# A change to a kernel

A Trainium2 kernel in Tile for eight cores. Each change is traced through the code before it is run; then its result is given, and at the end why.

## The inputs

From the reference program:

~~~python
kernel_name = 'mk_adj_preln_d4_adj_r2_9ab509'
~~~

The reference program's inputs, by name, type and shape, before any split over the cores:

~~~text
x: bfloat16 [128, 128, 256]
adj: bfloat16 [128, 128, 128]
L0_gnn_W1: bfloat16 [512, 256]
L0_gnn_b1: bfloat16 [512]
L0_gnn_gamma: bfloat16 [512]
L0_gnn_beta: bfloat16 [512]
L0_gnn_W2: bfloat16 [256, 512]
L0_gnn_b2: bfloat16 [256]
L1_gnn_W: bfloat16 [256, 256]
L1_gnn_b: bfloat16 [256]
L2_gnn_w: bfloat16 [256, 256]
L2_gnn_a: bfloat16 [256]
L3_gnn_W1: bfloat16 [256, 256]
L3_gnn_b1: bfloat16 [256]
L3_gnn_W2: bfloat16 [256, 256]
L3_gnn_b2: bfloat16 [256]
L3_gnn_W3: bfloat16 [256, 256]
L3_gnn_b3: bfloat16 [256]
~~~

## The kernel

This version passes the check below.

~~~python
from concourse import mybir
import concourse.bass as bass
A = mybir.AluOpType
F = mybir.ActivationFunctionType
BF = mybir.dt.bfloat16
FP = mybir.dt.float32
G = 4
NB = 4
EPS = 1e-5
def input_shard_spec():
    return {
        "x": (("core_a", "core_b", "hbm"), None, None),
        "adj": (("core_a", "core_b", "hbm"), None, None),
    }
class K:
    def __init__(self, tc, ins, outs, cp, sb, ps):
        self.tc, self.ins, self.outs = tc, ins, outs
        self.nc = tc.nc
        self.cp, self.sb, self.ps = cp, sb, ps
        self.last = {}
        self.n = 0
    MERGE = {"l0h": "h", "l1h": "h", "l2h": "h", "l3h": "h", "l1t": "t", "l2t": "t", "l0aT": "aT", "l1aT": "aT",
             "l2aT": "aT", "l3aT": "aT", "XU": "XT", "s2_": "sup", "s3_": "sup"}
    BUFS = {"h": 4, "t": 2, "aT": 4, "XT": 3, "sup": 3, "adjn": 4, "xn": 4, "adjT": 4, "A1T": 4, "A2": 3, "xb": 2,
            "rT": 2, "sq": 2, "z": 2, "th": 2, "tt": 2, "uu": 2, "ee": 2, "AT": 3, "H": 2, "HT": 2, "dd": 2, "HD": 2,
            "x1": 2, "xh": 2, "x2": 3, "x3": 2, "xc": 2, "o": 3}
    def st(self, shape, dt, name, pool=None):
        if pool is not None:
            return pool.tile(shape, dt, name=name)
        base = name.rstrip("0123456789")
        base = {"x": name[:2], "s": name[:-1], "A1T": "A1T", "A": "A2", "rs": name[:-1]}.get(base, base)
        tag = self.MERGE.get(base, base)
        return self.sb.tile(shape, dt, name=name, tag=tag, bufs=self.BUFS.get(tag, 4))
    def pt(self, shape=(128, 512), dt=FP):
        self.n += 1
        t = self.ps.tile(list(shape), dt, name=f"p{self.n}", tag="bank")
        return t
    def mm(self, tile, out, lhsT, rhs, start=True, stop=True):
        i = self.nc.tensor.matmul(out, lhsT, rhs, start=start, stop=stop)
        self.chain(tile, i)
    def tr(self, tile, out, in_):
        i = self.nc.tensor.transpose(out, in_, self.ident[:])
        self.chain(tile, i)
    def chain(self, tile, i):
        prev = self.last.get(id(tile))
        if prev is not None:
            self.tc.add_manual_dep(
                i.ins, prev.ins.name,
                mybir.DependencyInfo(mybir.DependencyClass.NoSync, mybir.DependencyReason.DATA),
                reason="bank order")
        self.last[id(tile)] = i
        self.keep = getattr(self, "keep", [])
        self.keep.append(tile)
    def load_batch(self, b):
        nc = self.nc
        adjn = self.st([128, G, 128], BF, f"adjn{b}")
        nc.sync.dma_start(out=adjn[:], in_=self.ins["adj"][b * G:(b + 1) * G].rearrange("g c e -> c g e"))
        xn = self.st([128, G, 256], BF, f"xn{b}")
        nc.sync.dma_start(out=xn[:], in_=self.ins["x"][b * G:(b + 1) * G].rearrange("g c d -> c g d"))
        return adjn, xn
    def consts(self):
        nc, cp, ins = self.nc, self.cp, self.ins
        v, a, g = nc.vector, nc.scalar, nc.gpsimd
        st = lambda s, d, n: self.st(s, d, n, cp)
        q = nc.scalar
        w1n = st([128, 4, 256], BF, "w1n")
        q.dma_start(out=w1n[:], in_=ins["L0_gnn_W1"][:, :].rearrange("(k p) d -> p k d", p=128))
        rows = st([16, 128], BF, "rows")
        for nm, lo, n in (("L0_gnn_b1", 0, 4), ("L0_gnn_gamma", 4, 4), ("L0_gnn_beta", 8, 4), ("L3_gnn_b1", 12, 2), ("L3_gnn_b2", 14, 2)):
            q.dma_start(out=rows[lo:lo + n, :], in_=ins[nm][:].rearrange("(k p) -> k p", p=128))
        w2n = st([128, 2, 512], BF, "w2n")
        q.dma_start(out=w2n[:], in_=ins["L0_gnn_W2"][:, :].rearrange("(k p) d -> p k d", p=128))
        def bload(nm):
            t = st([128, 256], BF, nm + "b")
            q.dma_start(out=t[:], in_=ins[nm][:].partition_broadcast(128))
            return t
        self.b2b = bload("L0_gnn_b2")
        def wload(nm):
            t = st([128, 2, 256], BF, nm)
            q.dma_start(out=t[:], in_=ins[nm][:, :].rearrange("(k p) d -> p k d", p=128))
            return t
        self.W_1 = wload("L1_gnn_W")
        b4 = st([4, 256], BF, "b4")
        q.dma_start(out=b4[:], in_=ins["L1_gnn_b"][:].partition_broadcast(4))
        self.w_2 = wload("L2_gnn_w")
        ab = bload("L2_gnn_a")
        self.W3 = [wload(f"L3_gnn_W{i}") for i in (1, 2, 3)]
        self.b3b = bload("L3_gnn_b3")
        identf = st([128, 128], FP, "identf")
        g.memset(identf[:], 1.0)
        g.affine_select(out=identf[:], in_=identf[:], pattern=[[1, 128]], compare_op=A.is_equal, fill=0.0, base=0, channel_multiplier=-1)
        self.ident = st([128, 128], BF, "ident")
        v.tensor_copy(self.ident[:], identf[:])
        self.ident4 = st([128, G, 128], BF, "ident4")
        for i in range(G):
            v.tensor_copy(self.ident4[:, i, :], self.ident[:])
        self.ones = st([128, 128], BF, "ones")
        v.memset(self.ones[:], 1.0)
        self.mhalf = st([128, G], FP, "mhalf")
        g.memset(self.mhalf[:], -0.5)
        self.sel8 = st([8, G, 128], BF, "sel8")
        s2 = st([8, G], FP, "sel2")
        v.tensor_tensor(s2[:], identf[0:8, 0:4], identf[0:8, 4:8], A.add)
        for i in range(G):
            v.tensor_scalar(self.sel8[:, i, :], self.ones[0:8, :], s2[:, i:i + 1], None, A.mult)
        self.bsel = st([4, G, 256], BF, "bsel")
        for i in range(G):
            v.tensor_scalar(self.bsel[:, i, :], b4[:], identf[0:4, i:i + 1], None, A.mult)
        pr = self.pt([128, 16], BF)
        i = nc.tensor.transpose(pr[:], rows[:], self.ident[0:16, 0:16])
        self.chain(pr, i)
        self.cols = st([128, 16], FP, "cols")
        v.tensor_copy(self.cols[:], pr[:])
        cols = self.cols
        self.W1T = st([128, 2, 512], BF, "W1T")
        for dc in range(2):
            p = self.pt([128, 512], BF)
            for hc in range(4):
                self.tr(p, p[:, hc * 128:(hc + 1) * 128], w1n[:, hc, dc * 128:(dc + 1) * 128])
            a.activation(self.W1T[:, dc, :], p[:], F.Copy)
        W2T = st([128, 4, 256], BF, "W2T")
        for hp in range(2):
            p = self.pt([128, 2, 256], BF)
            for k in range(2):
                for oc in range(2):
                    hc = hp * 2 + k
                    self.tr(p, p[:, k, oc * 128:(oc + 1) * 128], w2n[:, oc, hc * 128:(hc + 1) * 128])
            a.activation(W2T[:, hp * 2:hp * 2 + 2, :], p[:], F.Copy)
        gb = st([128, 4, 128], BF, "gb")
        bb = st([128, 4, 128], BF, "bb")
        for hc in range(4):
            v.tensor_scalar(gb[:, hc, :], self.ones[:], cols[:, 4 + hc:5 + hc], 1.0 / 512, A.mult, A.mult)
            v.tensor_scalar(bb[:, hc, :], self.ones[:], cols[:, 8 + hc:9 + hc], None, A.mult)
        p = self.pt([128, 2, 256])
        for hc in range(4):
            self.mm(p, p[:, 0, :], gb[:, hc, :], W2T[:, hc, :], start=hc == 0, stop=hc == 3)
        for hc in range(4):
            self.mm(p, p[:, 1, :], bb[:, hc, :], W2T[:, hc, :], start=hc == 0, stop=hc == 3)
        cm = st([128, 256], FP, "cm")
        v.tensor_copy(cm[:], p[:, 0, :])
        self.v0 = st([128, 256], FP, "v0")
        v.tensor_copy(self.v0[:], p[:, 1, :])
        self.W2c = st([128, 4, 256], BF, "W2c")
        for hc in range(4):
            v.scalar_tensor_tensor(self.W2c[:, hc, :], W2T[:, hc, :], cols[:, 4 + hc:5 + hc], cm[:], A.mult, A.subtract)
        wac = st([128, 2], FP, "wac")
        scr = st([128, 256], BF, "wascr")
        for k in range(2):
            v.tensor_tensor_reduce(scr[:], self.w_2[:, k, :], ab[:], op0=A.mult, op1=A.add, scale=1.0, scalar=0.0, accum_out=wac[:, k:k + 1])
        hi = st([128, 2], BF, "wahi")
        lo = st([128, 2], FP, "walo")
        hif = st([128, 2], FP, "wahif")
        v.tensor_copy(hi[:], wac[:])
        v.tensor_copy(hif[:], hi[:])
        v.tensor_tensor(lo[:], wac[:], hif[:], A.subtract)
        p = self.pt([128, 2, 128])
        for k in range(2):
            dh = st([128, 2, 128], BF, f"wad{k}")
            v.tensor_scalar(dh[:, 0, :], self.ident[:], hif[:, k:k + 1], None, A.mult)
            v.tensor_scalar(dh[:, 1, :], self.ident[:], lo[:, k:k + 1], None, A.mult)
            self.mm(p, p[:, k, :], self.ones[:], dh[:, 0, :], start=True, stop=False)
            self.mm(p, p[:, k, :], self.ones[:], dh[:, 1, :], start=False, stop=True)
        self.wab = st([128, 256], FP, "wab")
        v.tensor_copy(self.wab[:], p[:].rearrange("p a b -> p (a b)"))
    def ln(self, b, tag, x, extra=None, on_act=False):
        nc = self.nc
        v, a, g = nc.vector, nc.scalar, nc.gpsimd
        s6 = self.st([128, G, 6], FP, f"{tag}s6{b}")
        mv = self.st([128, G, 2], FP, f"{tag}mv{b}")
        for i in range(G):
            v.bn_stats(s6[:, i, :], x[:, i, :])
            v.bn_aggr(mv[:, i, :], s6[:, i, :])
        ve = self.st([128, G], FP, f"{tag}ve{b}")
        v.tensor_scalar(ve[:], mv[:, :, 1], EPS, None, A.add)
        rs = self.st([128, G], FP, f"{tag}rs{b}")
        g.tensor_tensor(rs[:], ve[:], self.mhalf[:], A.pow)
        if extra is not None:
            rs2 = self.st([128, G], FP, f"{tag}rx{b}")
            g.tensor_tensor(rs2[:], rs[:], extra[:], A.mult)
            rs = rs2
        nm = self.st([128, G], FP, f"{tag}nm{b}")
        v.scalar_tensor_tensor(nm[:], mv[:, :, 0], -1.0, rs[:], A.mult, A.mult)
        h = self.st([128, G, 256], BF, f"{tag}h{b}")
        if on_act:
            for i in range(G):
                a.activation(h[:, i, :], x[:, i, :], F.Relu, bias=nm[:, i:i + 1], scale=rs[:, i:i + 1])
        else:
            t = self.st([128, G, 256], BF, f"{tag}t{b}")
            for i in range(G):
                v.tensor_scalar(t[:, i, :], x[:, i, :], rs[:, i:i + 1], nm[:, i:i + 1], A.mult, A.add)
            v.tensor_scalar(h[:], t[:], 0.0, None, A.max)
        return h
    def left(self, b, tag, h, adjm):
        a = self.nc.scalar
        aT = self.st([128, 2, G * 128], BF, f"{tag}aT{b}")
        for dc in range(2):
            p = self.pt([128, G, 128])
            for i in range(G):
                self.mm(p, p[:, i, :], h[:, i, dc * 128:(dc + 1) * 128], adjm[:, i, :])
            a.activation(aT[:, dc, :], p[:].rearrange("p g n -> p (g n)"), F.Copy)
        return aT
    def batch(self, b, adjn, xn):
        nc = self.nc
        v, a, g = nc.vector, nc.scalar, nc.gpsimd
        st, pt, mm = self.st, self.pt, self.mm
        one = self.ones[:, 0:1]
        p = pt([128, G, 128], BF)
        for i in range(G):
            self.tr(p, p[:, i, :], adjn[:, i, :])
        adjT = st([128, G, 128], BF, f"adjT{b}")
        a.activation(adjT[:], p[:], F.Copy)
        H = st([128, G, 128], BF, f"H{b}")
        v.tensor_scalar(H[:], adjn[:], 0.0, None, A.not_equal)
        HT = st([128, G, 128], BF, f"HT{b}")
        v.tensor_scalar(HT[:], adjT[:], 0.0, None, A.not_equal)
        A1T = st([128, G, 128], BF, f"A1T{b}")
        v.tensor_tensor(A1T[:], HT[:], self.ident4[:], A.max)
        p = pt([128, 16])
        for i in range(G):
            mm(p, p[:, i:i + 1], H[:, i, :], one)
            mm(p, p[:, 4 + i:5 + i], HT[:, i, :], adjT[:, i, 0:1])
            mm(p, p[:, 8 + i:9 + i], A1T[:, i, :], one)
            mm(p, p[:, 12 + i:13 + i], adjT[:, i, :], one)
        sst = st([128, 16], FP, f"sst{b}")
        v.tensor_copy(sst[:], p[:])
        rc = st([128, 8], FP, f"rc{b}")
        v.tensor_scalar(rc[:], sst[:, 0:8], 2e-38, None, A.max)
        rr = st([128, 8], FP, f"rr{b}")
        v.reciprocal(rr[:], rc[:])
        Dn = st([128, G], FP, f"Dn{b}")
        v.scalar_tensor_tensor(Dn[:], sst[:, 4:8], 0.0, rr[:, 4:8], A.is_gt, A.mult)
        dinv = st([128, G], FP, f"dinv{b}")
        g.tensor_tensor(dinv[:], sst[:, 8:12], self.mhalf[:], A.pow)
        sd = st([128, G], BF, f"sd{b}")
        g.tensor_tensor(sd[:], sst[:, 8:12], dinv[:], A.mult)
        dd = st([128, G, 128], BF, f"dd{b}")
        for i in range(G):
            v.tensor_scalar(dd[:, i, :], self.ident[:], Dn[:, i:i + 1], None, A.mult)
        p = pt([128, G, 128])
        for i in range(G):
            mm(p, p[:, i, :], H[:, i, :], dd[:, i, :])
        HD = st([128, G, 128], BF, f"HD{b}")
        for i in range(G):
            a.activation(HD[:, i, :], p[:, i, :], F.Copy, scale=rr[:, i:i + 1])
        p = pt([128, G, 128])
        for i in range(G):
            mm(p, p[:, i, :], HT[:, i, :], HD[:, i, :])
        A2 = st([128, G, 128], BF, f"A2{b}")
        a.activation(A2[:], p[:], F.Copy)
        p = pt([4, 128])
        mm(p, p[:], sd[:], self.ident[:])
        sdT = st([4, 128], BF, f"sdT{b}")
        v.tensor_copy(sdT[:], p[:])
        h = self.ln(b, "l0", xn, on_act=True)
        xh = st([128, G, 256], BF, f"xh{b}")
        xb = st([128, G, 256], BF, f"xb{b}")
        for i in range(G):
            g.tensor_tensor(xb[:, i, :], xn[:, i, :], self.b2b[:], A.add)
        g.tensor_tensor(xh[:], xb[:], h[:], A.add)
        aT = self.left(b, "l0", h, A2)
        rT = st([128, 4, 512], BF, f"rT{b}")
        sq = st([128, 4, 512], BF, f"sq{b}")
        for hc in range(4):
            p = pt()
            for dc in range(2):
                mm(p, p[:], self.W1T[:, dc, hc * 128:(hc + 1) * 128], aT[:, dc, :], start=dc == 0, stop=dc == 1)
            a.activation(rT[:, hc, :], p[:], F.Relu, bias=self.cols[:, hc:hc + 1])
            if hc % 2:
                v.tensor_tensor(sq[:, hc, :], rT[:, hc, :], rT[:, hc, :], A.mult)
            else:
                g.tensor_tensor(sq[:, hc, :], rT[:, hc, :], rT[:, hc, :], A.mult)
        pz = []
        for j in range(2):
            p = pt([128, 2, 256])
            for k in range(2):
                i = 2 * j + k
                for hc in range(4):
                    mm(p, p[:, k, :], rT[:, hc, i * 128:(i + 1) * 128], self.W2c[:, hc, :], start=hc == 0, stop=hc == 3)
            pz.append(p)
        ps = pt([128, 8])
        for i in range(G):
            for hc in range(4):
                mm(ps, ps[:, i:i + 1], rT[:, hc, i * 128:(i + 1) * 128], one, start=hc == 0, stop=hc == 3)
        for i in range(G):
            for hc in range(4):
                mm(ps, ps[:, 4 + i:5 + i], sq[:, hc, i * 128:(i + 1) * 128], one, start=hc == 0, stop=hc == 3)
        ms = st([128, 8], FP, f"ms{b}")
        v.tensor_scalar(ms[:], ps[:], 1.0 / 512, None, A.mult)
        m2 = st([128, G], FP, f"m2{b}")
        v.tensor_tensor(m2[:], ms[:, 0:4], ms[:, 0:4], A.mult)
        va = st([128, G], FP, f"va{b}")
        v.tensor_tensor(va[:], ms[:, 4:8], m2[:], A.subtract)
        vb = st([128, G], FP, f"vb{b}")
        v.tensor_scalar(vb[:], va[:], 0.0, EPS, A.max, A.add)
        rs2 = st([128, G], FP, f"rs2{b}")
        g.tensor_tensor(rs2[:], vb[:], self.mhalf[:], A.pow)
        z = st([128, G, 256], BF, f"z{b}")
        for i in range(G):
            v.scalar_tensor_tensor(z[:, i, :], pz[i // 2][:, i % 2, :], rs2[:, i:i + 1], self.v0[:], A.mult, A.add)
        x1 = st([128, G, 256], BF, f"x1{b}")
        for j in range(2):
            p = pt([128, 2, 256])
            for k in range(2):
                mm(p, p[:, k, :], A2[:, 2 * j + k, :], z[:, 2 * j + k, :])
            v.tensor_tensor(x1[:, 2 * j:2 * j + 2, :], p[:], xh[:, 2 * j:2 * j + 2, :], A.add)
        h = self.ln(b, "l1", x1, extra=dinv)
        aT = self.left(b, "l1", h, A1T)
        th = st([128, G, 256], BF, f"th{b}")
        x2 = st([128, G, 256], BF, f"x2{b}")
        for j in range(2):
            p = pt([128, 2, 256])
            for k in range(2):
                i = 2 * j + k
                mm(p, p[:, k, :], sdT[:], self.bsel[:, i, :], start=True, stop=False)
                for dc in range(2):
                    mm(p, p[:, k, :], aT[:, dc, i * 128:(i + 1) * 128], self.W_1[:, dc, :], start=False, stop=dc == 1)
                a.activation(th[:, i, :], p[:, k, :], F.Tanh, scale=dinv[:, i:i + 1])
            v.tensor_tensor(x2[:, 2 * j:2 * j + 2, :], x1[:, 2 * j:2 * j + 2, :], th[:, 2 * j:2 * j + 2, :], A.add)
        h = self.ln(b, "l2", x2)
        s4 = st([128, G], FP, f"s4{b}")
        for i in range(G):
            scr = st([128, 256], BF, f"scr{b}")
            v.tensor_tensor_reduce(scr[:], h[:, i, :], self.wab[:], op0=A.mult, op1=A.add, scale=1.0, scalar=0.0, accum_out=s4[:, i:i + 1])
        s8 = st([128, 8], BF, f"s8{b}")
        v.tensor_copy(s8[:, 0:4], s4[:])
        v.tensor_tensor(s8[:, 4:8], s4[:], s8[:, 0:4], A.subtract)
        p = pt([8, 128])
        mm(p, p[:], s8[:], self.ident[:])
        sT = st([8, 128], BF, f"sT{b}")
        v.tensor_copy(sT[:], p[:])
        p = pt([128, G, 128])
        for i in range(G):
            mm(p, p[:, i, :], self.sel8[:, i, :], sT[:], start=True, stop=False)
            mm(p, p[:, i, :], sT[:], self.sel8[:, i, :], start=False, stop=True)
        tt = st([128, G, 128], FP, f"tt{b}")
        a.activation(tt[:], p[:], F.Tanh, scale=0.125)
        uu = st([128, G, 128], FP, f"uu{b}")
        v.scalar_tensor_tensor(uu[:], tt[:], 0.1, tt[:], A.mult, A.max)
        ee = st([128, G, 128], BF, f"ee{b}")
        a.activation(ee[:], uu[:], F.Exp, scale=8.0)
        AT = st([128, G, 128], BF, f"AT{b}")
        v.tensor_tensor(AT[:], ee[:], adjT[:], A.mult)
        p = pt([128, G])
        for i in range(G):
            mm(p, p[:, i:i + 1], AT[:, i, :], one)
        r1 = st([128, G], FP, f"r1{b}")
        v.reciprocal(r1[:], p[:])
        ra = st([128, G], FP, f"ra{b}")
        v.tensor_tensor(ra[:], r1[:], sst[:, 12:16], A.mult)
        aT = self.left(b, "l2", h, AT)
        x3 = st([128, G, 256], BF, f"x3{b}")
        for j in range(2):
            p = pt([128, 2, 256])
            for k in range(2):
                i = 2 * j + k
                for dc in range(2):
                    mm(p, p[:, k, :], aT[:, dc, i * 128:(i + 1) * 128], self.w_2[:, dc, :], start=dc == 0, stop=dc == 1)
                v.scalar_tensor_tensor(x3[:, i, :], p[:, k, :], ra[:, i:i + 1], x2[:, i, :], A.mult, A.add)
        h = self.ln(b, "l3", x3, on_act=True)
        xc = st([128, G, 256], BF, f"xc{b}")
        for i in range(G):
            g.tensor_tensor(xc[:, i, :], x3[:, i, :], self.b3b[:], A.add)
        aT = self.left(b, "l3", h, adjT)
        XT = st([128, 2, G * 128], BF, f"XT{b}")
        for hc in range(2):
            p = pt()
            for dc in range(2):
                mm(p, p[:], self.W3[0][:, dc, hc * 128:(hc + 1) * 128], aT[:, dc, :], start=dc == 0, stop=dc == 1)
            a.activation(XT[:, hc, :], p[:], F.Relu, bias=self.cols[:, 12 + hc:13 + hc])
        sup = self.support(b, "s2", XT, self.W3[1])
        XT = st([128, 2, G * 128], BF, f"XU{b}")
        for hc in range(2):
            p = pt([128, G, 128])
            for i in range(G):
                mm(p, p[:, i, :], sup[:, i, hc * 128:(hc + 1) * 128], adjT[:, i, :])
            a.activation(XT[:, hc, :], p[:].rearrange("p g n -> p (g n)"), F.Relu, bias=self.cols[:, 14 + hc:15 + hc])
        sup = self.support(b, "s3", XT, self.W3[2])
        o = st([128, G, 256], BF, f"o{b}")
        for j in range(2):
            p = pt([128, 2, 256])
            for k in range(2):
                mm(p, p[:, k, :], adjT[:, 2 * j + k, :], sup[:, 2 * j + k, :])
            v.tensor_tensor(o[:, 2 * j:2 * j + 2, :], p[:], xc[:, 2 * j:2 * j + 2, :], A.add)
        return o
    def support(self, b, tag, XT, W):
        sup = self.st([128, G, 256], BF, f"{tag}_{b}")
        for j in range(2):
            p = self.pt([128, 2, 256])
            for k in range(2):
                i = 2 * j + k
                for hc in range(2):
                    self.mm(p, p[:, k, :], XT[:, hc, i * 128:(i + 1) * 128], W[:, hc, :], start=hc == 0, stop=hc == 1)
            self.nc.scalar.activation(sup[:, 2 * j:2 * j + 2, :], p[:], F.Copy)
        return sup
    def gather(self, b, o, ep):
        tc, nc = self.tc, self.nc
        every = ep.tile([128, 8, G * 256], BF, name=f"every{b}", tag="every", bufs=2)
        with tc.collective(replica_groups=[list(range(8))], shared_outs=[every[:]], sems=1) as cc:
            (recv,) = cc.sems
            inc = cc.remote_dma_broadcast_einops(every[:], o[:].rearrange("p g d -> p (g d)"), remote_sem=recv, repeat="R p f -> S p R f")
            cc.wait_inc(recv, inc, acquire=[every[:]])
        ov = self.outs[0][:, :, :].rearrange("(r q) c d -> c r q d", r=8)
        for r in range(8):
            nc.sync.dma_start(out=ov[:, r, b * G:(b + 1) * G, :], in_=every[:, r, :].rearrange("p (g d) -> p g d", g=G))
def kernel(tc, ins, outs):
    with (
        tc.sbuf_pool(name="cp", bufs=1) as cp,
        tc.sbuf_pool(name="io", bufs=1) as io,
        tc.sbuf_pool(name="sb", bufs=1) as sb,
        tc.tile_pool(name="ps", bufs=8, space=bass.MemoryType.PSUM) as ps,
    ):
        k = K(tc, ins, outs, cp, sb, ps)
        loads = [k.load_batch(0)]
        k.consts()
        loads += [k.load_batch(b) for b in range(1, NB)]
        for b in range(NB):
            o = k.batch(b, *loads[b])
            k.gather(b, o, io)
~~~

## The check

Each version is built for the chip and then run in the instruction-level simulator with its race detector on. The run must end, and the outputs must be finite and agree with the reference within bounds. A version can fail by a data race, a semaphore race, a deadlock, NaN or inf, wrong values, a read of memory that it has not written, or a refusal by the build. The simulator fills memory that was never written with NaN and refuses most reads of bytes that still belong to an earlier tile. Tile gives a tile its slot at its first write; tiles of one tag take their slots in the order in which the code first writes them, while other ready work may be reordered; a deadlock over slots is found when the kernel is built.

## Change 1, to the kernel above

~~~diff
--- before.py
+++ after.py
@@ -19,21 +19,19 @@
         self.cp, self.sb, self.ps = cp, sb, ps
         self.last = {}
         self.n = 0
-    MERGE = {"l0h": "h", "l1h": "h", "l2h": "h", "l3h": "h", "l1t": "t", "l2t": "t", "l0aT": "aT", "l1aT": "aT",
-             "l2aT": "aT", "l3aT": "aT", "XU": "XT", "s2_": "sup", "s3_": "sup"}
-    BUFS = {"h": 4, "t": 2, "aT": 4, "XT": 3, "sup": 3, "adjn": 4, "xn": 4, "adjT": 4, "A1T": 4, "A2": 3, "xb": 2,
-            "rT": 2, "sq": 2, "z": 2, "th": 2, "tt": 2, "uu": 2, "ee": 2, "AT": 3, "H": 2, "HT": 2, "dd": 2, "HD": 2,
-            "x1": 2, "xh": 2, "x2": 3, "x3": 2, "xc": 2, "o": 3}
+        self.cur = 3
+    RING = {"xn", "xb", "xh", "x1", "x2", "x3", "xc", "th", "z", "tt", "uu", "o", "l0h", "l1h", "l2h", "l3h",
+            "l1t", "l2t", "l0aT", "l1aT", "l2aT", "l3aT", "XT", "XU", "s2_", "s3_"}
     def st(self, shape, dt, name, pool=None):
         if pool is not None:
             return pool.tile(shape, dt, name=name)
-        base = name.rstrip("0123456789")
-        base = {"x": name[:2], "s": name[:-1], "A1T": "A1T", "A": "A2", "rs": name[:-1]}.get(base, base)
-        tag = self.MERGE.get(base, base)
-        return self.sb.tile(shape, dt, name=name, tag=tag, bufs=self.BUFS.get(tag, 4))
+        base, b = name[:-1], name[-1]
+        if base in self.RING:
+            return self.sb.tile(shape, dt, name=name, tag=f"ring{b}", bufs=8)
+        return self.sb.tile(shape, dt, name=name, tag=name)
     def pt(self, shape=(128, 512), dt=FP):
         self.n += 1
-        t = self.ps.tile(list(shape), dt, name=f"p{self.n}", tag="bank")
+        t = self.ps.tile(list(shape), dt, name=f"p{self.n}", tag=f"bank{self.cur}")
         return t
     def mm(self, tile, out, lhsT, rhs, start=True, stop=True):
         i = self.nc.tensor.matmul(out, lhsT, rhs, start=start, stop=stop)
@@ -58,18 +56,33 @@
         xn = self.st([128, G, 256], BF, f"xn{b}")
         nc.sync.dma_start(out=xn[:], in_=self.ins["x"][b * G:(b + 1) * G].rearrange("g c d -> c g d"))
         return adjn, xn
-    def consts(self):
+    def early(self):
+        nc, cp = self.nc, self.cp
+        v, g = nc.vector, nc.gpsimd
+        st = lambda s, d, n: self.st(s, d, n, cp)
+        identf = self.identf = st([128, 128], FP, "identf")
+        g.memset(identf[:], 1.0)
+        g.affine_select(out=identf[:], in_=identf[:], pattern=[[1, 128]], compare_op=A.is_equal, fill=0.0, base=0, channel_multiplier=-1)
+        self.ident = st([128, 128], BF, "ident")
+        v.tensor_copy(self.ident[:], identf[:])
+        self.ident4 = st([128, G, 128], BF, "ident4")
+        for i in range(G):
+            v.tensor_copy(self.ident4[:, i, :], self.ident[:])
+        self.ones = st([128, 128], BF, "ones")
+        v.memset(self.ones[:], 1.0)
+        self.mhalf = st([128, G], FP, "mhalf")
+        g.memset(self.mhalf[:], -0.5)
+    def load_consts(self):
         nc, cp, ins = self.nc, self.cp, self.ins
-        v, a, g = nc.vector, nc.scalar, nc.gpsimd
         st = lambda s, d, n: self.st(s, d, n, cp)
         q = nc.scalar
-        w1n = st([128, 4, 256], BF, "w1n")
-        q.dma_start(out=w1n[:], in_=ins["L0_gnn_W1"][:, :].rearrange("(k p) d -> p k d", p=128))
-        rows = st([16, 128], BF, "rows")
+        self.w1n = st([128, 4, 256], BF, "w1n")
+        q.dma_start(out=self.w1n[:], in_=ins["L0_gnn_W1"][:, :].rearrange("(k p) d -> p k d", p=128))
+        self.rows = st([16, 128], BF, "rows")
         for nm, lo, n in (("L0_gnn_b1", 0, 4), ("L0_gnn_gamma", 4, 4), ("L0_gnn_beta", 8, 4), ("L3_gnn_b1", 12, 2), ("L3_gnn_b2", 14, 2)):
-            q.dma_start(out=rows[lo:lo + n, :], in_=ins[nm][:].rearrange("(k p) -> k p", p=128))
-        w2n = st([128, 2, 512], BF, "w2n")
-        q.dma_start(out=w2n[:], in_=ins["L0_gnn_W2"][:, :].rearrange("(k p) d -> p k d", p=128))
+            q.dma_start(out=self.rows[lo:lo + n, :], in_=ins[nm][:].rearrange("(k p) -> k p", p=128))
+        self.w2n = st([128, 2, 512], BF, "w2n")
+        q.dma_start(out=self.w2n[:], in_=ins["L0_gnn_W2"][:, :].rearrange("(k p) d -> p k d", p=128))
         def bload(nm):
             t = st([128, 256], BF, nm + "b")
             q.dma_start(out=t[:], in_=ins[nm][:].partition_broadcast(128))
@@ -80,24 +93,18 @@
             q.dma_start(out=t[:], in_=ins[nm][:, :].rearrange("(k p) d -> p k d", p=128))
             return t
         self.W_1 = wload("L1_gnn_W")
-        b4 = st([4, 256], BF, "b4")
-        q.dma_start(out=b4[:], in_=ins["L1_gnn_b"][:].partition_broadcast(4))
+        self.b4 = st([4, 256], BF, "b4")
+        q.dma_start(out=self.b4[:], in_=ins["L1_gnn_b"][:].partition_broadcast(4))
         self.w_2 = wload("L2_gnn_w")
-        ab = bload("L2_gnn_a")
+        self.ab = bload("L2_gnn_a")
         self.W3 = [wload(f"L3_gnn_W{i}") for i in (1, 2, 3)]
         self.b3b = bload("L3_gnn_b3")
-        identf = st([128, 128], FP, "identf")
-        g.memset(identf[:], 1.0)
-        g.affine_select(out=identf[:], in_=identf[:], pattern=[[1, 128]], compare_op=A.is_equal, fill=0.0, base=0, channel_multiplier=-1)
-        self.ident = st([128, 128], BF, "ident")
-        v.tensor_copy(self.ident[:], identf[:])
-        self.ident4 = st([128, G, 128], BF, "ident4")
-        for i in range(G):
-            v.tensor_copy(self.ident4[:, i, :], self.ident[:])
-        self.ones = st([128, 128], BF, "ones")
-        v.memset(self.ones[:], 1.0)
-        self.mhalf = st([128, G], FP, "mhalf")
-        g.memset(self.mhalf[:], -0.5)
+    def consts(self):
+        nc, cp, ins = self.nc, self.cp, self.ins
+        v, a, g = nc.vector, nc.scalar, nc.gpsimd
+        st = lambda s, d, n: self.st(s, d, n, cp)
+        w1n, w2n, rows, b4, ab = self.w1n, self.w2n, self.rows, self.b4, self.ab
+        identf = self.identf
         self.sel8 = st([8, G, 128], BF, "sel8")
         s2 = st([8, G], FP, "sel2")
         v.tensor_tensor(s2[:], identf[0:8, 0:4], identf[0:8, 4:8], A.add)
@@ -203,6 +210,7 @@
         nc = self.nc
         v, a, g = nc.vector, nc.scalar, nc.gpsimd
         st, pt, mm = self.st, self.pt, self.mm
+        self.cur = b
         one = self.ones[:, 0:1]
         p = pt([128, G, 128], BF)
         for i in range(G):
@@ -252,6 +260,7 @@
         sdT = st([4, 128], BF, f"sdT{b}")
         v.tensor_copy(sdT[:], p[:])
         h = self.ln(b, "l0", xn, on_act=True)
+        yield
         xh = st([128, G, 256], BF, f"xh{b}")
         xb = st([128, G, 256], BF, f"xb{b}")
         for i in range(G):
@@ -269,6 +278,15 @@
                 v.tensor_tensor(sq[:, hc, :], rT[:, hc, :], rT[:, hc, :], A.mult)
             else:
                 g.tensor_tensor(sq[:, hc, :], rT[:, hc, :], rT[:, hc, :], A.mult)
+        ps = pt([128, 8])
+        for i in range(G):
+            for hc in range(4):
+                mm(ps, ps[:, i:i + 1], rT[:, hc, i * 128:(i + 1) * 128], one, start=hc == 0, stop=hc == 3)
+        for i in range(G):
+            for hc in range(4):
+                mm(ps, ps[:, 4 + i:5 + i], sq[:, hc, i * 128:(i + 1) * 128], one, start=hc == 0, stop=hc == 3)
+        ms = st([128, 8], FP, f"ms{b}")
+        v.tensor_scalar(ms[:], ps[:], 1.0 / 512, None, A.mult)
         pz = []
         for j in range(2):
             p = pt([128, 2, 256])
@@ -277,15 +295,6 @@
                 for hc in range(4):
                     mm(p, p[:, k, :], rT[:, hc, i * 128:(i + 1) * 128], self.W2c[:, hc, :], start=hc == 0, stop=hc == 3)
             pz.append(p)
-        ps = pt([128, 8])
-        for i in range(G):
-            for hc in range(4):
-                mm(ps, ps[:, i:i + 1], rT[:, hc, i * 128:(i + 1) * 128], one, start=hc == 0, stop=hc == 3)
-        for i in range(G):
-            for hc in range(4):
-                mm(ps, ps[:, 4 + i:5 + i], sq[:, hc, i * 128:(i + 1) * 128], one, start=hc == 0, stop=hc == 3)
-        ms = st([128, 8], FP, f"ms{b}")
-        v.tensor_scalar(ms[:], ps[:], 1.0 / 512, None, A.mult)
         m2 = st([128, G], FP, f"m2{b}")
         v.tensor_tensor(m2[:], ms[:, 0:4], ms[:, 0:4], A.mult)
         va = st([128, G], FP, f"va{b}")
@@ -381,7 +390,7 @@
             for k in range(2):
                 mm(p, p[:, k, :], adjT[:, 2 * j + k, :], sup[:, 2 * j + k, :])
             v.tensor_tensor(o[:, 2 * j:2 * j + 2, :], p[:], xc[:, 2 * j:2 * j + 2, :], A.add)
-        return o
+        self.gather(b, o, self.io)
     def support(self, b, tag, XT, W):
         sup = self.st([128, G, 256], BF, f"{tag}_{b}")
         for j in range(2):
@@ -407,12 +416,17 @@
         tc.sbuf_pool(name="cp", bufs=1) as cp,
         tc.sbuf_pool(name="io", bufs=1) as io,
         tc.sbuf_pool(name="sb", bufs=1) as sb,
-        tc.tile_pool(name="ps", bufs=8, space=bass.MemoryType.PSUM) as ps,
+        tc.tile_pool(name="ps", bufs=2, space=bass.MemoryType.PSUM) as ps,
     ):
         k = K(tc, ins, outs, cp, sb, ps)
+        k.io = io
+        k.early()
         loads = [k.load_batch(0)]
+        k.load_consts()
+        loads += [k.load_batch(b) for b in range(1, NB)]
+        bt = [k.batch(b, *loads[b]) for b in range(NB)]
+        next(bt[0])
         k.consts()
-        loads += [k.load_batch(b) for b in range(1, NB)]
         for b in range(NB):
-            o = k.batch(b, *loads[b])
-            k.gather(b, o, io)
+            for _ in bt[b]:
+                pass
~~~

### Trace

1. Hunks in order.
 - `st`: sb tags change from shared names to `ring{b}` (8 slots) for the names in `RING`, and otherwise one tag per tile name. `BUFS` goes.
 - `pt`: tag `bank{cur}` replaces `bank`; the pool's bufs fall from 8 to 2.
 - `consts` splits into `early` (identf, ident, ident4, ones, mhalf), `load_consts` (the DMAs, with w1n, rows, w2n, b4 and ab kept on `self`) and `consts`.
 - `batch`: sets `self.cur = b`, yields after the l0 norm, moves the `ps`/`ms` block ahead of `pz`, and ends in `self.gather`.
 - `kernel`: builds generators, runs batch 0 to its yield, then `consts`, then all batches.

2. Names. `base, b = name[:-1], name[-1]` gives "xn0" → "xn", "l0aT0" → "l0aT", "s2_0" → "s2_", "XU0" → "XU"; all are in `RING`. "s40" gives "s4", "x10" gives "x1", and "rs20" keeps its own tag. Constants such as "wad0" pass a pool and return earlier. The four `scr0` tiles share one slot and nothing reads them, so each is released after its write on the Vector queue. No `sb` tag mixes batches.

3. Ring order for one batch, by first write: 1 xn, 2 l0h, 3 xb, 4 xh, 5 l0aT, 6 z, 7 x1, 8 l1t, 9 l1h, 10 l1aT, 11 th, 12 x2, 13 l2t, 14 l2h, 15 tt, 16 uu, 17 l2aT, 18 x3, 19 l3h, 20 xc, 21 l3aT, 22 XT, 23 s2_, 24 XU, 25 s3_, 26 o. `xb` precedes `xh` because `g.tensor_tensor(xh[:], xb[:], h[:], A.add)` comes after the xb loop. All are 2048 bytes: BF 4·256, BF 2·512, or FP 4·128 for tt and uu.

4. Can tile n ever wait on tile n−8 whose last reader comes later?
 - First trips: l1h takes xn, last read by the xb adds. l1aT takes l0h, last read by `xh` and `left`. th takes xb; x2 takes xh, last read by the x1 add.
 - Middle: l2t←l0aT, l2h←z, tt←x1 (last read by the x2 add), uu←l1t, l2aT←l1h, x3←l1aT.
 - Last: l3h←th, xc←x2 (last read by the x3 op), l3aT←l2t, XT←l2h (last read by `left(b, "l2", h, AT)`), s2_←tt, XU←uu, s3_←l2aT, o←x3 (read by the l3 norm and xc).
 Every predecessor's final reader feeds the new tile or stands before it without depending on it. No slot cycle arises, even with strictly rotating slots.

5. PSUM: four tags by two slots, one 2 KiB bank each, is 8 banks. Which tag does `consts` use? `cur` starts at 3, but `next(bt[0])` runs `self.cur = b` with b = 0 first, so `consts` draws on bank0. Its tiles come after batch 0's first part and before the rest, and each is evacuated by a copy or activation that needs nothing from the later batch code.

6. Two live banks per batch: the `pz` list holds both. With the old order, `ps` would be a third tile needed by `rs2` before `z` could release either. The moved block closes this: `v.tensor_scalar(ms[:], ps[:], ...)` frees `ps` before pz[1] needs its slot. After `ms`, the path m2, va, vb, rs2 uses no PSUM, so z runs and frees both before the x1 banks. Elsewhere `left`, `support`, the x2 and x3 loops, and the attention banks hold at most two tiles, each read by the next Vector or Scalar instruction.

7. Accumulation groups: in `ps`, each column runs hc 0..3 contiguously, then the next column starts. The Trainium skill's PSUM page says `first_mm` clears bits, not data, over the bank and written quadrants; a finished column keeps its value because nothing adds to it again. `chain` keeps this order with a NoSync edge per tile, and the skill's TensorE page has matmuls complete in program order. The reordered blocks share only rT as input.

8. New reads before the yield: `ident`, `ident4`, `ones`, `mhalf`, adjn and xn. `k.early()` writes the first four, and `load_batch` the rest. `W1T`, `cols`, `b2b`, `W2c`, `v0` and `sdT`'s partner `bsel` are read only after the yield, with `consts` traced before that. `self.b2b` comes from `load_consts`. `identf = self.identf` serves sel2 and bsel. No attribute is missing.

9. Generators: batch 0 resumes with `cur` still 0; batches 1 to 3 set it on entry. Each ends in `self.gather(b, o, self.io)`, with `k.io = io` set before. The gathers keep their order 0..3 and their own waits; `every` keeps two slots. No semaphore line changes.

10. SBUF bytes per partition, small tiles padded to 32.
 - One batch: ring 16384; ten 1024 tiles (adjn, adjT, H, HT, A1T, dd, HD, A2, ee, AT) 10240; rT and sq 8192; scr 512; sdT and sT 512; sst 64; fourteen 32-byte tiles 448; norms 4·224 + 32 = 928. Sum 37280; times four is 149120.
 - io: 2·16384 = 32768.
 - cp: loads 11520; early tiles 2080; sel8, sel2, bsel, cols, W1T, W2T 7264; gb, bb, cm, v0 4096; W2c 2048; wac, wascr, wahi, walo, wahif 640; wad0 and wad1 1024; wab 1024. Sum 29696.
 Total 211584. The skill's SBUF page gives about 208 KiB usable, so about 1,200 bytes remain. It fits, narrowly; any reserve not printed (for constants or the collective) would have to exceed that margin to matter.

11. Operand legality: no instruction gains a new operand kind. Gpsimd still reads SBUF only (`sst`, `vb`, `ve`, `sq`), and `ps` is read by Vector.

12. Weighing. The riskiest changes are the two-bank limit, closed by evacuating `ps` through `ms` ahead of `pz`, and the eight-slot ring, closed by the pairs in step 4. The remaining exposure is SBUF space with about 1,200 bytes spare, which could lead to a build refusal if more is reserved than the printed figures show. The expectation is that the version builds, runs to the end and gives the same values.

Verdict before the run: it passes the check (chance of passing: 82 in 100).

### Result

The version passed the check.

## Why change 1 passed

A near version deadlocked:

~~~text
concourse.bass_interp.DeadlockException: Deadlock detected!
Tile p21_406 (needed by I-407, InstMatmult from kernel.py::37) is waiting for a slot of tag 'bank0' of pool 'ps' (bufs=2); all of that tag's slots are held by p19_388, p20_397.
Tile p60_875 (needed by I-876, InstMatmult from kernel.py::37) is waiting for a slot of tag 'bank1' of pool 'ps' (bufs=2); all of that tag's slots are held by p58_857, p59_866.
Tile p99_1343 (needed by I-1344, InstMatmult from kernel.py::37) is waiting for a slot of tag 'bank2' of pool 'ps' (bufs=2); all of that tag's slots are held by p97_1325, p98_1334.
[cut]
~~~

From that version to this one:

~~~diff
--- before.py
+++ after.py
@@ -279,4 +279,13 @@
             else:
                 g.tensor_tensor(sq[:, hc, :], rT[:, hc, :], rT[:, hc, :], A.mult)
+        ps = pt([128, 8])
+        for i in range(G):
+            for hc in range(4):
+                mm(ps, ps[:, i:i + 1], rT[:, hc, i * 128:(i + 1) * 128], one, start=hc == 0, stop=hc == 3)
+        for i in range(G):
+            for hc in range(4):
+                mm(ps, ps[:, 4 + i:5 + i], sq[:, hc, i * 128:(i + 1) * 128], one, start=hc == 0, stop=hc == 3)
+        ms = st([128, 8], FP, f"ms{b}")
+        v.tensor_scalar(ms[:], ps[:], 1.0 / 512, None, A.mult)
         pz = []
         for j in range(2):
@@ -287,13 +296,4 @@
                     mm(p, p[:, k, :], rT[:, hc, i * 128:(i + 1) * 128], self.W2c[:, hc, :], start=hc == 0, stop=hc == 3)
             pz.append(p)
-        ps = pt([128, 8])
-        for i in range(G):
-            for hc in range(4):
-                mm(ps, ps[:, i:i + 1], rT[:, hc, i * 128:(i + 1) * 128], one, start=hc == 0, stop=hc == 3)
-        for i in range(G):
-            for hc in range(4):
-                mm(ps, ps[:, 4 + i:5 + i], sq[:, hc, i * 128:(i + 1) * 128], one, start=hc == 0, stop=hc == 3)
-        ms = st([128, 8], FP, f"ms{b}")
-        v.tensor_scalar(ms[:], ps[:], 1.0 / 512, None, A.mult)
         m2 = st([128, G], FP, f"m2{b}")
         v.tensor_tensor(m2[:], ms[:, 0:4], ms[:, 0:4], A.mult)
~~~

Each batch now draws its PSUM tiles from its own tag `bank{cur}` with two slots, because `ps` is built with `bufs=2`. The riskiest place is the second layer-0 product: `pz` holds both of its tiles until the `z` loop reads them, and `z` needs `rs2`, which comes from `ms`, which comes from `ps`.

Here `ps` is filled first, and `v.tensor_scalar(ms[:], ps[:], 1.0 / 512, None, A.mult)` reads it, so its slot is free again for the second `pz` tile. From `ms` to `rs2` there is no PSUM tile, so `z` can run and release both.

The near version traced the `ps` block after `pz`. Its message says that `p21_406` waits for `bank0`, held by `p19_388` and `p20_397`. Counting `pt` calls (5 before the yield, 7 in `consts`, 2 in `left`, 4 for `rT`), p19 and p20 are the two `pz` tiles and p21 is `ps`. `p60_875` and `p99_1343` show the same in `bank1` and `bank2`.

The rule comes from the message and the language: a slot frees only after its tile's last access, and here that access, a read by the `z` loop, depended on the waiting tile. In the earlier kernel eight slots of one tag held all three.

On a chip. No chip run of this version is shown, and a pass in the simulator leaves that open.

The trace in hindsight. Step 6 decided it: it named the two `pz` banks, the third tile and the `ms` line that frees it. Step 11 is false in one item: "Gpsimd still reads SBUF only (`sst`, `vb`, `ve`, `sq`)". Gpsimd writes `sq` for even `hc` and reads `rT`; both are in SBUF, so the conclusion stands. The ring order of 26 tiles, the step-4 pairs and the sum of 211584 bytes recount correctly. The pass settles the open doubt of step 10: the build accepted the space with about 1,200 bytes spare by that sum. It also shows that the eight-slot ring of step 4 builds without a slot cycle.

To carry over. When a shared PSUM tag is split into small per-batch tags, count the tiles alive together at each point, and check that no held tile's last reader depends on a tile still waiting for a slot of that tag.
